# A change to a kernel

A Trainium2 kernel in raw Bass. Each change is traced through the code before it is run; then its result is given, and at the end why.

## The inputs

From the reference program:

~~~python
kernel_name = 'mk_adaln_d1_jaxref_r8_2c10f5'
~~~

The reference program's inputs, by name, type and shape:

~~~text
L0_attn_hidden_states: float32 [16, 256, 128]
L0_attn_Wq: float32 [256, 128]
L0_attn_Wk: float32 [256, 128]
L0_attn_Wv: float32 [128, 128]
L0_attn_Wo: float32 [128, 128]
L0_ffn_Ws: float32 [128, 8]
L0_ffn_bs: float32 [8]
L0_ffn_W1: float32 [8, 128, 512]
L0_ffn_b1: float32 [8, 512]
L0_ffn_W2: float32 [8, 512, 128]
L0_ffn_b2: float32 [8, 128]
L0_c: float32 [16, 128]
L0_wmod: float32 [128, 768]
~~~

## The kernel

This version passes the check below. Parts that the changes do not touch are left out, as marked.

~~~python
import concourse.bass as bass
from concourse import mybir
from contextlib import ExitStack
def adaln_block_kernel(
    nc: bass.Bass,
    x: bass.AP,
    wqk: bass.AP,
    wv: bass.AP,
    wo: bass.AP,
    ws: bass.AP,
    bs: bass.AP,
    w1: bass.AP,
# ... lines 13 to 18 left out
):
# ... lines 20 to 22 left out
    i32 = mybir.dt.int32
# ... lines 24 to 26 left out
    AX = mybir.AxisListType
    P = 128
    NTOK, D = x.shape
    NB = c.shape[0]
    SEQ = NTOK // NB
    NT = NTOK // P
# ... lines 33 to 35 left out
    UT = 4
    UTOK = UT * P
    UNITS = NT // UT
    BK = 64
    NE = ws.shape[1]
# ... lines 41 to 45 left out
    EPS_DEN = 2e-12
    ROW = 2 * D + NE
    NC = 8
    NXG = 5
    NOB = 3
# ... lines 51 to 56 stand in the diff
    W2 = 132
    rows = nc.dram_tensor("token_rows", (NTOK, ROW), fp32).ap()
    modrow = nc.dram_tensor("mod_rows", (4, NB * D), fp32).ap()
    ctx = ExitStack()
    with ctx:
        def sb(name, shape, dt):
            return ctx.enter_context(nc.sbuf_tensor(name, shape, dt))
        def sem(name):
            return ctx.enter_context(nc.semaphore(name))
        xall = sb("xall", [P, NT, D], fp32)
# ... lines 67 to 70 left out
        wqk_sb = sb("wqk_sb", [P, 4, P], fp32)
        wv_sb = sb("wv_sb", [P, 2, PAIRS * HD], fp32)
        wo_sb = sb("wo_sb", [P, D], fp32)
        ident = sb("ident", [P, P], fp32)
        ones_f = sb("ones_f", [P, P], fp32)
        mask = sb("mask", [P, 2, BK], fp32)
        half_neg = sb("half_neg", [P, UT], fp32)
# ... lines 78 to 82 left out
        stats1 = sb("stats1", [P, UT, 6], fp32)
        mom1 = [sb(f"mom1_{p}", [P, UT, 2], fp32) for p in range(2)]
        vare1 = sb("vare1", [P, UT], fp32)
        rstd1 = [sb(f"rstd1_{p}", [P, UT], fp32) for p in range(2)]
        xn1 = sb("xn1", [P, UT, D], fp32)
# ... lines 88 to 103 left out
        iota_i = area_f[:, taken[0]:taken[0] + CT + CAP].bitcast(i32)
        own2 = area_f[:, taken[0] + CT + CAP:taken[0] + CT + CAP + P].rearrange("p (h e c) -> p h e c", h=2, e=NE)
        area_b = area[:, :, :, :].rearrange("p a h t -> p (a h t)")
        p_all = area_f[:, 0:NTOK // 2]
        p_odd = area_f[:, NTOK // 2:NTOK // 2 + NACT]
        pr_rep = area_f[:, NTOK:NTOK + NTOK // 2].rearrange("p (t e c) -> p t e c", t=NT, e=NE)
        hits = area_b[:, 4 * NTOK - NTOK // 2:4 * NTOK]
        signs = area_b[:, 3 * NTOK:3 * NTOK + NACT]
# ... lines 112 to 125 left out
        head_i = sb("head_i", [P, 1], i32)
        head_odd = sb("head_odd", [P, 1], i32)
        head_m = sb("head_m", [P, 2], fp32)
        csum = sb("csum", [P, 4], fp32)
        xc1 = sb("xc1", [P, UT, D], fp32)
        row_i = sb("row_i", [P, 1], i32)
# ... lines 132 to 148 left out
        last_stats = sb("last_stats", [P, 2, 6], fp32)
        last_mom = sb("last_mom", [P, 2, 2], fp32)
        last_vare = sb("last_vare", [P, 2], fp32)
        last_rstd = sb("last_rstd", [P, 2], fp32)
# ... lines 153 to 158 stand in the diff
        sm = sb("sm", [P, NT], fp32)
        rsm = sb("rsm", [P, NT], fp32)
        pr = sb("pr", [P, NE, NT], fp32)
        pr_te = sb("pr_te", [P, NT, NE], fp32)
        cnt = sb("cnt", [P, 1], fp16)
        cnt_s = sb("cnt_s", [P, 1], fp16)
        reached = sb("reached", [P, NE * NC], fp32)
        steps_up = sb("steps_up", [P, 1], fp32)
        delta = sb("delta", [P, 1], i32)
        next_base = sb("next_base", [P, 2], i32)
        base = sb("base", [P, 2], i32)
        digits = sb("digits", [P, len(SHIFTS)], i32)
        part_i = sb("part_i", [P, 1], i32)
        fold = sb("fold", [P, NE * NC], fp16)
        fold_s = sb("fold_s", [P, NE * NC], fp16)
        own = sb("own", [P, NE * NC], fp32)
# ... lines 175 to 179 left out
        after = sb("after", [P, P], bf16)
        slot = sb("slot", [P, CT], fp32)
        slot_i = sb("slot_i", [P, CAP], mybir.dt.int16)
        pick = sb("pick", [P, 2, 4, 2 * NT + 1], bf16)
        pick_t = sb("pick_t", [P, 4, P], bf16)
        at_block = sb("at_block", [P, 1], i32)
        block_first = sb("block_first", [P, 1], fp32)
        n_tile = sb("n_tile", [P, 2, 2], bf16)
        first = sb("first", [P, 2, 2], fp32)
        begun = sb("begun", [P, 4, CAP], bf16)
        low = sb("low", [P, 2, CT, P], bf16)
        inside = sb("inside", [P, NE, CT], fp32)
        idx = sb("idx", [P, NE, CT], i32)
# ... lines 193 to 199 stand in the diff
        s_x1t = sem("second_unit_loaded")
        s_wa = sem("projection_weights_loaded")
        s_wb = sem("output_weights_loaded")
        s_wf = sem("ffn_weights_loaded")
# ... lines 204 to 251 left out
        s_mol = sem("last_moments_ready")
# ... lines 253 to 262 left out
        s_h2t = sem("h2_t_ready")
        s_lgp = sem("logits_psum")
        s_lg = sem("logits_ready")
        s_cb = sem("routing_consts_ready")
# ... lines 267 to 280 stand in the diff
        s_cnt = sem("counted")
        s_cns = sem("signs_summed")
        s_tot = sem("totals_psum")
        s_rch = sem("reached_counted")
# ... lines 285 to 314 left out
        NX = 3
# ... lines 316 to 332 left out
        def _(eng):
# ... lines 334 to 339 left out
            eng.dma_start(wqk_sb[:, :, :], wqk.rearrange("p (g m) -> p g m", g=4)).then_inc(s_wa, 16)
            eng.dma_start(wv_sb[:, :, :], wv.rearrange("p (a m) -> p a m", a=2)).then_inc(s_wa, 16)
            eng.dma_start(xall[:, UT:2 * UT, :], xv[:, UT:2 * UT, :]).then_inc(s_x1t, 16)
            eng.dma_start(wo_sb[:, :], wo).then_inc(s_wb, 16)
            eng.dma_start(ws_sb[:, :], ws).then_inc(s_wb, 16)
            eng.dma_start(bs_sb[:, :], bs.unsqueeze(0).broadcast_to([P, NE])).then_inc(s_wb, 16)
            eng.wait_ge(s_x, 16)
            for n in range(NX - 1):
                t0, t1 = (2 * UT + k * (NT - 2 * UT) // (NX - 1) for k in (n, n + 1))
                eng.dma_start(xall[:, t0:t1, :], xv[:, t0:t1, :]).then_inc(s_x, 16)
# ... lines 350 to 354 left out
            for n, t in enumerate((ga_sb, cb_sb, sb_sb)):
                eng.dma_start(t[:, :, :].rearrange("p b d -> p (b d)"),
                              modrow[n, :].unsqueeze(0).broadcast_to([P, NB * D])).then_inc(s_bc, 16)
# ... lines 358 to 371 left out
            def store_gate(v, bb):
                b = v * 2 + bb
                eng.dma_start(rows[bass.ds(b * SEQ, SEQ), D:2 * D],
                              modrow[3, bass.ds(b * D, D)].unsqueeze(0).broadcast_to([SEQ, D])).then_inc(s_gbrow, 16)
# ... lines 376 to 392 left out
        def _(eng):
# ... lines 394 to 396 left out
            nc.gpsimd.memset(ident[:, :], 0.0).then_inc(s_k0, 1)
# ... lines 398 to 412 left out
            eng.dma_start(b2_sb[:, :, :].rearrange("p e d -> p (e d)"),
                          b2.rearrange("e d -> (e d)").unsqueeze(0).broadcast_to([P, NE * D])).then_inc(s_bias, 16)
            def routing_constants():
# ... lines 416 to 446 left out
                nc.gpsimd.tensor_tensor(fold[:, :], ident[:, 0:P // 2], ident[:, P // 2:P], ALU.add).then_inc(s_ci, 1)
                eng.wait_ge(s_ci, 3)
                nc.gpsimd.tensor_scalar(fold_s[:, :], fold[:, :], -0.5, None, ALU.mult)
                nc.gpsimd.affine_select(out=before32[:, :], in_=blk32[:, :], compare_op=ALU.is_gt, fill=0.0, base=0,
                                        pattern=[[1, P]], channel_multiplier=-1).then_inc(s_cb, 1)
            def rstd(n, s_mo, s_ve, s_rs, mom, vare, rs):
# ... lines 453 to 455 left out
                nc.gpsimd.tensor_scalar(vare, mom[:, :, 1], EPS_LN, None, ALU.add).then_inc(s_ve, 1)
# ... lines 457 to 462 left out
            def residual_add(v, bb):
                eng.wait_ge(s_x1o[bb], 16 * v + 16)
                eng.wait_ge(s_ga, 2 * v + bb + 1)
                t0 = v * UT + 2 * bb
                nc.gpsimd.tensor_tensor(x1[bb][:, :, :], gated[:, :, :], xall[:, bass.ds(t0, 2), :], ALU.add)\
                    .then_inc(s_x1, 1)
            def modulate2(v, bb):
# ... lines 470 to 473 left out
                nc.gpsimd.tensor_tensor(h2c[:, :, :], xn2[:, :, :],
                                        cb_sb[:, bass.ds(b, 1), :].broadcast_to([P, 2, D]), ALU.mult).then_inc(s_h2c, 1)
                eng.wait_ge(s_h2c, n + 2)
                nc.gpsimd.tensor_tensor(h2[bb][:, :, :], h2c[:, :, :],
                                        sb_sb[:, bass.ds(b, 1), :].broadcast_to([P, 2, D]), ALU.add).then_inc(s_h2, 1)
            def normalise1(u, par):
                eng.wait_ge(s_rs1, u + 1)
                wait(eng, s_htp, u)
                per_token = lambda t: t.unsqueeze(2).broadcast_to([P, UT, D])
                nc.gpsimd.tensor_tensor(xc1[:, :, :], xall[:, bass.ds(u * UT, UT), :], per_token(mom1[par][:, :, 0]),
                                        ALU.subtract).then_inc(s_xc1, 1)
                eng.wait_ge(s_xc1, u)
                k = nc.gpsimd.tensor_tensor(xn1[:, :, :], xc1[:, :, :], per_token(rstd1[par][:, :]), ALU.mult)
# ... lines 487 to 489 left out
            def unit(u, par, first, last):
                v = u - 1
                if not last:
                    normalise1(u + 1, 1 - par)
                if first:
# ... lines 495 to 497 left out
                if not first:
# ... lines 499 to 501 left out
                    modulate2(v, 0)
                    rstd2_of(v, 1)
                    modulate2(v, 1)
                if not (isinstance(u, int) and u >= UNITS - 2):
# ... lines 506 to 512 stand in the diff
            eng.wait_ge(s_vel, 1)
            nc.gpsimd.tensor_tensor(last_rstd[:, :], last_vare[:, :], half_neg[:, 0:2], ALU.pow).then_inc(s_rsl, 1)
            def gather(e, j0=0, j1=CT):
                if j0 == 0 and e >= NXG:
# ... lines 517 to 523 left out
            def scatter(e):
                if e:
                    eng.wait_ge(s_sc, 16 * CT * e)
                for j in range(CT):
                    eng.wait_ge(s_o, CT * e + j + 1)
                    eng.indirect_dma_start(out=out[:, :],
                                           out_offset=bass.IndirectOffsetOnAxis(ap=idx[:, e, j:j + 1].bitcast(u32), axis=0),
                                           in_=o_sb[e % NOB][:, j, :], in_offset=None, compute_op=ALU.add)\
# ... lines 532 to 558 left out
        def _(eng):
            eng.dma_start(xall[:, 0:UT, :], x.rearrange("(t p) d -> p t d", p=P)[:, 0:UT, :]).then_inc(s_x, 16)
            eng.wait_ge(s_c, 16)
            nc.scalar.activation(c_exp[:, :], c_sb[:, :], ACT.Exp, scale=-1.0).then_inc(s_mod[0], 1)
            eng.wait_ge(s_const, 1)
            for p in range(2):
                k = nc.scalar.activation(v_bd[p][:, :, :, :].rearrange("p j r d -> p (j r d)")
                                         .rearrange("p (a b) -> p a b", b=P),
                                         ones_f[:, :].unsqueeze(1).broadcast_to([P, 16, P]), ACT.Copy, scale=0.0)
            k.then_inc(s_vz, 1)
            def q_copy(u, g, par):
                eng.wait_ge(s_qp, 2 * u + g + 1)
                nc.scalar.activation(q_sb[par][g], ps[:, B_FR if g else B_F2, :], ACT.Copy).then_inc(s_q, 1)
# ... lines 572 to 585 left out
            def v_copies(u, par):
                eng.wait_ge(s_vp, u + 1)
                for rows_of, at in ((slice(BK, P), HD + 1), (slice(0, BK), 0)):
                    k = nc.scalar.activation(v_bd[par][rows_of, :, :, at:at + HD].rearrange("p j r d -> p (j r) d"),
                                             ps[rows_of, B_F2, :].rearrange("p (a d) -> p a d", d=HD), ACT.Copy)
# ... lines 591 to 605 left out
            def h2_copy(v, bb, bank=B_PO):
                eng.wait_ge(s_h2p, 2 * v + bb + 1)
                nc.scalar.activation(h2_t[:, :], ps[:, bank, 0:SEQ], ACT.Copy).then_inc(s_h2t, 1)
# ... lines 609 to 613 left out
            def unit(u, par, first, last):
                v = u - 1
                square2(u, 0)
                if not first and not (isinstance(u, int) and u == 1):
# ... lines 618 to 623 left out
                if not last:
# ... lines 625 to 628 left out
                if not first:
                    h2_copy(v, 0)
                if not last:
                    q_copy(u + 1, 0, 1 - par)
                    k_copy(u + 1, 1 - par)
                square(u, 1, 1, 0)
                square(u, 1, 1, 1)
# ... lines 636 to 659 stand in the diff
                with nc.allow_low_precision(reason="whole numbers up to 2048 are exact in float16"):
# ... lines 661 to 667 stand in the diff
                eng.wait_ge(s_ptk, h + 1)
                nc.scalar.activation(pick_t[:, h:4:2, 0:P - 1],
                                     ps[:, PRE_BANK[h], 0:2 * P].rearrange("p (a q) -> p a q", a=2)[:, :, 0:P - 1],
                                     ACT.Copy).then_inc(s_pkt, 1)
# ... lines 672 to 678 left out
        def _(eng):
            eng.sem_inc(s_lg, 1)
            nc.vector.memset(begun[:, 0, :], 0.0).then_inc(s_fill, 1)
            eng.wait_ge(s_mod[0], 1)
            nc.vector.tensor_scalar(c_den[:, :], c_exp[:, :], 1.0, None, ALU.add).then_inc(s_mod[1], 1)
            eng.wait_ge(s_mod[1], 1)
            nc.vector.reciprocal(c_sig[:, :], c_den[:, :]).then_inc(s_mod[2], 1)
            eng.wait_ge(s_mod[2], 1)
            nc.vector.tensor_tensor(c_silu[:, :], c_sb[:, :], c_sig[:, :], ALU.mult).then_inc(s_mod[3], 1)
            def moments1(n, par):
                wait(eng, s_mo1, n)
                for t in range(UT):
                    k = nc.vector.bn_stats(stats1[:, t, :],
                                           xall[:, bass.ds(n * UT + t, 1), :].rearrange("p o d -> p (o d)"))
# ... lines 693 to 696 left out
                for t in range(UT):
                    k = nc.vector.bn_aggr(mom1[par][:, t, :], stats1[:, t, :])
                k.then_inc(s_mo1, 1)
            def k_copy(u, par):
# ... lines 701 to 703 left out
                for h in range(2):
                    k = nc.vector.tensor_scalar(k_bd[par][1][:, :, h, :], src, head_m[:, h:h + 1], None, ALU.mult)
                k.then_inc(s_k[1], 1)
            def mask_first(u, qd, bb):
                eng.wait_ge(s_sq, 6 * u + 3 * qd + bb + 2)
                w = wgt[bb]
                m2 = mask[:, :, :].rearrange("p a q -> p (a q)").unsqueeze(1).broadcast_to([P, 4, 2 * BK])
                m1 = mask[:, 0:1, :].broadcast_to([P, 4, BK])
                d = w[:, :, 1, 0:2 * BK]
                nc.vector.scalar_tensor_tensor(d, d, 1.0, m2, ALU.add, ALU.mult)
                d = w[:, :, 0, 0:BK]
                nc.vector.scalar_tensor_tensor(d, d, 1.0, m1, ALU.add, ALU.mult).then_inc(s_mk, 1)
            def mask_2(u, qd):
                eng.wait_ge(s_sq, 6 * u + 3 * qd + 1)
                d = wgt2[qd][:, :, :, 0:BK].rearrange("p c b q -> p (c b) q")
                nc.vector.scalar_tensor_tensor(d, d, 1.0, mask[:, 0:1, :].broadcast_to([P, 8, BK]), ALU.add, ALU.mult)\
                    .then_inc(s_mk, 1)
            def y_out(Q, bb, qd):
                eng.wait_ge(s_pv, Q + 1)
                nc.vector.tensor_scalar(csum[:, 1:4], ps[:, B_PV, SEQ:SEQ + 3], csum[:, 0:1], None, ALU.add).then_inc(s_cs, 1)
# ... lines 724 to 728 left out
            def y_norm(v, bb):
# ... lines 730 to 734 left out
                nc.vector.reciprocal(rec[:, :, :], y_s[:, :, HD:2 * HD + 2:HD + 1]).then_inc(s_rec, 1)
# ... lines 736 to 785 left out
            def logits(v, bb, bank=B_PO):
                swapped = isinstance(v, int) and v == UNITS - 1
                eng.wait_ge(s_lgp, 2 * v + (2 - bb if swapped else bb + 1))
                nc.vector.tensor_tensor(lg[:, :, bass.ds(v * UT + 2 * bb, 2)],
                                        ps[:, bank, SEQ:SEQ + 2 * NE].rearrange("p (t e) -> p e t", t=2),
                                        bs_sb[:, :].unsqueeze(2).broadcast_to([P, NE, 2]), ALU.add).then_inc(s_lg, 1)
# ... lines 792 to 801 left out
            nc.vector.tensor_scalar(head_m[:, 1:2], head_odd[:, :], 1.0 / FD, None, ALU.mult).then_inc(s_hm, 1)
            eng.wait_ge(s_hm, 2)
            nc.vector.tensor_scalar(head_m[:, 0:1], head_m[:, 1:2], -1.0, 1.0, ALU.mult, ALU.add).then_inc(s_hm, 1)
# ... lines 805 to 807 left out
            nc.vector.tensor_scalar(eps_at[:, 1:2], row_i[:, :], 2 * HD + 1, EPS_DEN, ALU.is_equal, ALU.mult).then_inc(s_hm, 1)
            eng.wait_ge(s_hm, 5)
            nc.vector.tensor_tensor(csum[:, 0:1], eps_at[:, 0:1], eps_at[:, 1:2], ALU.add).then_inc(s_hm, 1)
# ... lines 811 to 826 left out
            for h in range(2):
                k = nc.vector.tensor_scalar(k_bd[0][0][:, :, h, :], ps[:, B_FR, :].rearrange("p (b k) -> p b k", k=BK),
                                            head_m[:, h:h + 1], None, ALU.mult)
            k.then_inc(s_k[0], 1)
            def mod_rows():
                eng.wait_ge(s_mod[12], 1)
                nc.vector.tensor_copy(mod_sb[:, :, :].rearrange("b n d -> b (n d)")[:, 0:512], ps[0:NB, B_PO, :])
                nc.vector.tensor_copy(mod_sb[:, :, :].rearrange("b n d -> b (n d)")[:, 512:768], ps[0:NB, B_PV, 0:256])\
                    .then_inc(s_mod[7], 1)
            def gates():
                eng.wait_ge(s_mod[7], 1)
                g = mod_sb[:, 2:6:3, :]
                nc.vector.tensor_scalar(g_sign[:, :, :], g, 0.0, 2.0, ALU.is_ge, ALU.mult)
                nc.vector.scalar_tensor_tensor(g_mag[:, :, :], g, -1.0, g, ALU.mult, ALU.max).then_inc(s_mod[8], 1)
# ... lines 841 to 843 left out
                nc.vector.scalar_tensor_tensor(modout[:, 0:4:3, :], g_sign[:, :, :], 1.0, g_mag[:, :, :],
                                               ALU.subtract, ALU.mult)
                nc.vector.tensor_scalar(modout[:, 1, :], mod_sb[:, 4, :], 1.0, None, ALU.add)
                nc.vector.tensor_copy(modout[:, 2, :], mod_sb[:, 3, :]).then_inc(s_mod[9], 1)
            def unit(u, par, first, last):
# ... lines 849 to 851 left out
                if not first:
# ... lines 853 to 856 left out
                if not first and not (isinstance(u, int) and u == 1):
                    logits(v - 1, 1)
                if first:
                    mod_rows()
                mask_first(u, 0, 0)
                if first:
                    gates()
                if not first:
# ... lines 865 to 871 left out
                if not first:
# ... lines 873 to 875 left out
                if not first:
# ... lines 877 to 879 left out
                if not first:
                    normalise2(v, 1)
                y_out(4 * u + 1, 1, 0)
                if not first:
                    logits(v, 0)
                if not (isinstance(u, int) and u >= UNITS - 2):
# ... lines 886 to 891 stand in the diff
            y_out(4 * v + 2, 0, 1)
            logits(v - 1, 1)
            y_norm(v, 0)
            y_out(4 * v + 3, 1, 1)
# ... lines 896 to 901 stand in the diff
            for t in range(2):
                k = nc.vector.bn_stats(last_stats[:, t, :], x1[1][:, t, :])
            k.then_inc(s_stl, 1)
            eng.wait_ge(s_stl, 1)
            alone(eng)
# ... lines 907 to 912 stand in the diff
            nc.vector.tensor_tensor(h2c[:, :, :], xn2[:, :, :], cb_sb[:, 2 * v:2 * v + 1, :].broadcast_to([P, 2, D]), ALU.mult)\
                .then_inc(s_h2c, 1)
            eng.wait_ge(s_rsl, 1)
            for t in range(2):
                k = nc.vector.tensor_scalar(last_xn2[:, t, :], x1[1][:, t, :], last_mom[:, t, 0:1], last_rstd[:, t:t + 1],
                                            ALU.subtract, ALU.mult)
# ... lines 919 to 921 left out
            nc.vector.tensor_tensor(h2[0][:, :, :], h2c[:, :, :], sb_sb[:, 2 * v:2 * v + 1, :].broadcast_to([P, 2, D]), ALU.add)\
                .then_inc(s_h2, 1)
            eng.wait_ge(s_cb, 2)
            for n, shift in enumerate(SHIFTS):
                k = nc.vector.tensor_scalar(digits[:, n:n + 1], part_i[:, :], NC - 1, shift, ALU.bitwise_and,
# ... lines 927 to 930 left out
            nc.vector.tensor_scalar(block_first[:, :], at_block[:, :], 0.0, -float(NT), ALU.is_equal, ALU.mult)\
                .then_inc(s_bf, 1)
            eng.wait_ge(s_bf, 2)
            nc.vector.tensor_scalar(pick_t[:, 2:4, P - 1:P], block_first[:, :].unsqueeze(1).broadcast_to([P, 2, 1]), 1.0, None,
                                    ALU.add).then_inc(s_bf, 1)
            logits(v, 1, T_BANK)
            logits(v, 0)
            done = [0]
            def link(ins):
                done[0] += 1
# ... lines 941 to 966 stand in the diff
                    eng.wait_ge(s_pex, 2)
                eng.wait_ge(s_bs, n + 2)
                c0 = 0 if last else NACT
                with nc.allow_low_precision(reason="whole numbers up to 2048 are exact in float16"):
                    nc.vector.tensor_scalar(hits[:, c0:], p_all[:, c0:], base[:, 1:2].bitcast(fp32), 0.0, ALU.is_ge, ALU.add,
                                            accum_out=cnt[:, :]).then_inc(s_cnt, 1)
                summed = shift >= 9
                if summed:
                    nc.vector.tensor_scalar(next_base[:, 0:1], base[:, 0:1], -2.0 ** shift, None, ALU.add)
                    nc.vector.scalar_tensor_tensor(next_base[:, 1:2], base[:, 0:1], -2.0 ** shift,
                                                   digits[:, n + 1:n + 2], ALU.add, ALU.add).then_inc(s_nb, 1)
                elif not last:
                    nc.vector.tensor_copy(next_base[:, 0:1], base[:, 0:1])
                    nc.vector.tensor_tensor(next_base[:, 1:2], base[:, 0:1], digits[:, n + 1:n + 2], ALU.bitwise_or)
                eng.wait_ge(s_tot, n + 1)
                nc.vector.scalar_tensor_tensor(reached[:, :], ps[:, 4, 0:NE * NC], float(CAP if last else CAP - NACT),
                                               own[:, :], ALU.is_ge, ALU.mult, accum_out=steps_up[:, :])                    .then_inc(s_rch, 1)
                eng.wait_ge(s_rch, n + 1)
                if summed:
                    eng.wait_ge(s_nb, n + 1)
                    nc.vector.scalar_tensor_tensor(base[:, :], steps_up[:, :].broadcast_to([P, 2]), 2.0 ** shift,
                                                   next_base[:, :], ALU.mult, ALU.add).then_inc(s_bs, 1)
                    continue
                nc.vector.tensor_scalar(delta[:, :], steps_up[:, :], -1.0, 2.0 ** shift, ALU.add, ALU.mult)\
                    .then_inc(s_dl, 1)
                eng.wait_ge(s_dl, n - sum(t >= 9 for t in SHIFTS) + 1)
                if last:
                    nc.vector.tensor_tensor(base[:, 0:1], base[:, 0:1], delta[:, :], ALU.bitwise_or).then_inc(s_bs, 1)
                else:
                    nc.vector.tensor_tensor(base[:, :], next_base[:, :], delta[:, :].broadcast_to([P, 2]),
                                            ALU.bitwise_or).then_inc(s_bs, 1)
            eng.wait_ge(s_bs, len(SHIFTS) + 2)
            nc.vector.tensor_scalar(thr_sel[:, :], sel[:, :], base[:, 0:1].bitcast(fp32), None, ALU.mult)\
                .then_inc(s_ts, 1)
            eng.wait_ge(s_thp, 1)
            for h in range(2):
                thr_b = ps[:, 4, 64 + 4 * h:68 + 4 * h].unsqueeze(2).broadcast_to([P, 4, NT])
                nc.vector.tensor_tensor(pick[:, h, :, 1:NT + 1], pr[:, 4 * h:4 * h + 4, :], thr_b, ALU.is_gt)
                nc.vector.tensor_tensor(pick[:, h, :, NT + 1:2 * NT + 1], pr[:, 4 * h:4 * h + 4, :], thr_b, ALU.is_equal)\
                    .then_inc(s_pick, 1)
            for h in range(2):
                eng.wait_ge(s_fp, h + 1)
                nc.vector.tensor_copy(first[:, h, :], ps[:, FIRST_BANK[h], 0:2]).then_inc(s_first, 1)
                eng.wait_ge(s_first, h + 1)
                for a in range(2):
                    k = nc.vector.tensor_scalar(begun[:, 2 * a + h, :], slot_i[:, :], first[:, h, a:a + 1], None, ALU.is_ge)
                k.then_inc(s_beg, 1)
            def count_inside(e, j0=0, j1=CT):
# ... lines 1015 to 1019 left out
                for j in range(j0, j1):
                    k = nc.vector.tensor_scalar(low[:, e % 2, j, 0:P - 1], ps[:, bank, j * P:(j + 1) * P - 1],
                                                slot[:, j:j + 1], -float(P), ALU.is_le, ALU.add,
# ... lines 1023 to 1030 left out
            nc.vector.scalar_tensor_tensor(idx[:, 0, 0:1], ps[:, SLOT_BANK[4], P - 1:P], float(P), inside[:, 0, 0:1],
                                           ALU.mult, ALU.add).then_inc(s_idx0, 1)
            count_inside(0, 1, CT)
            for e in range(NE):
# ... lines 1035 to 1038 left out
                nc.vector.scalar_tensor_tensor(idx[:, e, j0:], ps[:, SLOT_BANK[e], (j0 + 1) * P - 1:512:P], float(P),
                                               inside[:, e, j0:], ALU.mult, ALU.add).then_inc(s_idx, 1)
# ... lines 1041 to 1045 left out
            for n, (e, j0, j1) in enumerate(PIECES):
# ... lines 1047 to 1051 left out
                for j in range(j0, j1):
# ... lines 1053 to 1059 left out
                    nc.vector.scalar_tensor_tensor(o_sb[e % NOB][:, j, :], o_b[:, j, :],
                                                   g[:, j, 2 * D + e:2 * D + e + 1], g[:, j, D:2 * D],
                                                   ALU.mult, ALU.mult).then_inc(s_o, 1)
# ... lines 1063 to 1065 left out
        def _(eng):
            mm = nc.tensor.matmul
            tr = nc.tensor.transpose
# ... lines 1069 to 1095 left out
            def score(par, qd, bb, key, cc, col):
                t0 = bb * SEQ
                r = slice(2 * FD * cc, 2 * FD * cc + 2 * FD)
                return mm(ps[:, cc, col:col + SEQ - key * BK],
                          k_bd[par][qd][r, 4 * bb + key, :, :].rearrange("p a k -> p (a k)"),
                          q_sb[par][qd][r, t0 + key * BK:t0 + SEQ], start=True, stop=True)
# ... lines 1102 to 1115 left out
            def weighted(u, par, qd, bb):
# ... lines 1117 to 1121 left out
                for j in range(4):
                    for cc in range(4):
                        k = mm(ps[32 * cc:32 * cc + 32, B_PV, j * BK:SEQ + (3 if j < 3 else 0)],
# ... lines 1125 to 1127 left out
            def project_out(v, bb, bank=B_PO):
                eng.wait_ge(s_yd, 2 * v + bb + 1)
                if bb == 0:
                    eng.wait_ge(s_lg, 2 * v + 1)
                elif bank == B_PO:
                    eng.wait_ge(s_ga, 2 * v + 1)
                for t in range(2):
                    k = mm(ps[:, bank, SEQ + t * P:SEQ + (t + 1) * P], y_d[bb][:, t * P:(t + 1) * P], wo_sb[:, :],
                           start=True, stop=True)
                k.then_inc(s_at, 1)
            def to_h2_t(v, bb, last=False):
                if last and bb:
# ... lines 1140 to 1142 left out
                eng.wait_ge(s_ga, 2 * v + (1 if last and bb == 0 else 2))
                if bb and not last:
                    eng.wait_ge(s_lg, 2 * v + 2)
                bank = T_BANK if last and bb else B_PO
                for t in range(2):
                    k = tr(ps[:, bank, t * P:(t + 1) * P], h2[bb][:, t, :], ident[:, :])
                k.then_inc(s_h2pl if last and bb else s_h2p, 1)
            def route(v, bb, bank=B_PO):
                if bank == T_BANK:
# ... lines 1152 to 1154 left out
                h_now = last_h2_t if bank == T_BANK else h2_t
                for t in range(2):
                    k = mm(ps[:, bank, SEQ + t * NE:SEQ + (t + 1) * NE], h_now[:, t * P:(t + 1) * P], ws_sb[:, :],
                           start=True, stop=True)
# ... lines 1159 to 1165 stand in the diff
            eng.wait_ge(s_fill, 1)
            keep_busy(8)
            eng.wait_ge(s_const, 1)
            eng.wait_ge(s_mod[3], 1)
            tr(ps[:, 0, 0:NB], c_silu[:, :], ident[0:NB, 0:NB]).then_inc(s_mod[4], 1)
            eng.wait_ge(s_mod[5], 1)
            eng.wait_ge(s_mod[10], 16)
            mm(ps[:, 0, NB:2 * NB], wmod_sb[:, D:2 * D], c_t[:, :], start=True, stop=True)
            mm(ps[:, 0, 2 * NB:3 * NB], wmod_sb[:, 0:D], c_t[:, :], start=True, stop=True).then_inc(s_mod[6], 1)
# ... lines 1175 to 1182 left out
            def unit(u, par, first, last):
                v = u - 1
                later = not first and not (isinstance(u, int) and u == 1)
# ... lines 1186 to 1188 left out
                if first:
                    mm(ps[0:NB, B_PO, :], c_t[:, :], wmod_sb[:, 0:512], start=True, stop=True)
                    mm(ps[0:NB, B_PV, 0:256], c_t[:, :], wmod_sb[:, 512:768], start=True, stop=True).then_inc(s_mod[12], 1)
# ... lines 1192 to 1198 left out
                if not first:
# ... lines 1200 to 1202 left out
                if first:
                    eng.wait_ge(s_mod[7], 1)
                weighted(u, par, 0, 0)
                if not last:
                    to_h_t(u + 1)
                if not first:
                    project_out(v, 1)
                scores_2(u, par, 1)
                if not last:
# ... lines 1212 to 1214 left out
                if not first:
                    to_h2_t(v, 0)
                if not last:
                    project_k(u + 1, 0)
                scores(u, par, 1, 1)
                if not first:
                    route(v, 0)
                if not last:
# ... lines 1223 to 1232 left out
            keep_warm(3)
            eng.wait_ge(s_ys, 2 * v + 2)
            keep_warm(1)
            eng.wait_ge(s_rec, 2 * v + 2)
            keep_warm(2)
            project_out(v, 1, T_BANK)
            keep_warm(2)
# ... lines 1240 to 1250 stand in the diff
            to_h2_t(v, 0, True)
# ... lines 1252 to 1278 stand in the diff
                if not last:
                    eng.wait_ge(s_cns, n + 1)
# ... lines 1281 to 1286 stand in the diff
            for h in range(2):
                eng.wait_ge(s_pick, h + 1)
                for a in range(2):
                    for q in range(4):
                        k = mm(ps[32 * q:32 * q + 32, NUM_BANK[h], a:a + 1], pick[:, h, q, 1 + 32 * a:33 + 32 * a],
                               upto[:, P - 1:P], start=True, stop=True)
                k.then_inc(s_ntp, 1)
                for a in range(2):
                    for q in range(4):
                        at = ps[32 * q:32 * q + 32, PRE_BANK[h], a * P:(a + 1) * P]
                        mm(at, pick[:, h, q, 1 + 32 * a:33 + 32 * a], upto[:, :], start=True, stop=False)
                        k = mm(at, pick[:, h, q, 32 * a:32 + 32 * a], after[:, :], start=False, stop=True)
# ... lines 1299 to 1301 left out
                mm(ps[:, at, 0:2], before32[:, :], n_tile[:, h, :], start=True, stop=False, skip_group_check=True)
                mm(ps[:, at, 1:2], blk32[:, :], n_tile[:, h, 0:1], start=False, stop=True, skip_group_check=True)\
                    .then_inc(s_fp, 1)
            for h in range(2):
# ... lines 1306 to 1309 left out
                for j in range(CT):
                    for a in range(2):
                        for q in range(4):
                            g = 2 * a + h
                            bank = SLOT_BANK[4 if h == j == q == 0 else 4 * h + q]
                            k = mm(ps[:, bank, j * P:(j + 1) * P],
# ... lines 1316 to 1321 left out
            def to_x_t(n):
# ... lines 1323 to 1331 left out
                for j in range(j0, j1):
                    k = tr(ps[:, 6 + n % 2, j * P:(j + 1) * P], xg[e % NXG][:, j, 0:D], ident[:, :])
                k.then_inc(s_xtp, 1)
            to_x_t(0)
            for n, (e, j0, j1) in enumerate(PIECES):
                eng.wait_ge(s_xt, n + 1)
                for k in range(FC):
# ... lines 1339 to 1342 left out
                    mm(ps[:, k, j0 * P:j1 * P], w1_sb[:, e, k * P:(k + 1) * P], x_t[n % 2][:, j0 * P:j1 * P],
# ... lines 1344 to 1349 left out
                for j in range(j0, j1):
                    if CT * e + j >= 2:
                        eng.wait_ge(s_ob, CT * e + j - 1)
                    for k in range(FC):
                        last = mm(ps[:, 4 + j % 2, j * P:(j + 1) * P], g_sb[:, k, j * P:(j + 1) * P], w2_sb[:, e, k, :],
                                  start=(k == 0), stop=(k == FC - 1))
                    last.then_inc(s_op, 1)
# ... lines 1357 to 1388 left out
~~~

## The check

Each version is built for the chip and then run in the instruction-level simulator with its race detector on. The run must end, and the outputs must be finite and agree with the reference within bounds. A version can fail by a data race, a semaphore race, a deadlock, NaN or inf, wrong values, a read of memory that it has not written, or a refusal by the build. The simulator fills memory that was never written with NaN and refuses most reads of bytes that still belong to an earlier tile.

## Change 1, to the kernel above

~~~diff
--- before.py
+++ after.py
@@ -51,6 +51,8 @@
     PIECES = [(e, 0, CT) for e in range(NE - 1)] + [(NE - 1, 0, 2), (NE - 1, 2, CT)]
     LATE = NXG + 1
     NACT = 1024
+    NA = NT - 2 * UT
+    NODD = NACT // 64
     SHIFTS = [27, 24, 21, 18, 15, 12, 9, 6, 3, 0]
     COL0, COL3, COL1 = 0, 256, 320
     WH = 260
@@ -153,6 +155,9 @@
         last_xn2 = sb("last_xn2", [P, 2, D], fp32)
         last_h2_t = sb("last_h2_t", [P, SEQ], fp32)
         lg = sb("lg", [P, NE, NT], fp32)
+        pair4 = sb("pair4", [P, 4, NA], fp32)
+        pair2 = sb("pair2", [P, 2, NA], fp32)
+        pr_odd = sb("pr_odd", [P, NE, NODD], fp32)
         mx = sb("mx", [P, NT], fp32)
         sh = sb("sh", [P, NE, NT], fp32)
         ex = sb("ex", [P, NE, NT], fp32)
@@ -193,7 +198,7 @@
         o_sb = [sb(f"o_sb{n}", [P, CT, D], fp32) for n in range(NOB)]
         ps = ctx.enter_context(nc.psum_tensor("ps", [P, 8, 512], fp32))
         B_F2, B_PV, B_FR, B_PO = 4, 5, 6, 7
-        T_BANK = 0
+        T_BANK = 6
         SLOT_BANK = [6, 0, 1, 2, 3, 7, 4, 5]
         PRE_BANK, NUM_BANK, FIRST_BANK = [2, 5], [0, 7], [1, 4]
         s_x = sem("x_loaded")
@@ -267,14 +272,27 @@
         s_ci = sem("iota_ready")
         s_bias = sem("ffn_biases_loaded")
         s_blk = sem("quadrant_blocks_ready")
+        s_mxa = sem("early_maximum_step")
+        s_sha = sem("early_logits_shifted")
+        s_exa = sem("early_exp_ready")
+        s_sma = sem("early_sum_step")
+        s_rsa = sem("early_reciprocal")
+        s_pra = sem("early_probs_ready")
+        s_odd = sem("odd_probs_ready")
+        s_repa = sem("early_probs_repeated")
+        s_repo = sem("odd_probs_repeated")
+        s_repl = sem("last_probs_repeated")
+        s_rep2 = sem("first_half_repeated")
+        s_ptpa = sem("early_probs_by_candidate_psum")
+        s_ptpo = sem("odd_probs_by_candidate_psum")
+        s_ptpl = sem("last_probs_by_candidate_psum")
+        s_ptp2 = sem("first_half_by_candidate_psum")
         s_r = sem("routing_vector_step")
         s_sh = sem("logits_shifted")
         s_ex = sem("exp_ready")
         s_pr = sem("probs_ready")
         s_pte = sem("probs_by_token")
         s_pro = sem("probs_stored")
-        s_ptp = sem("probs_by_candidate_psum")
-        s_rep = [sem(f"probs_repeated_{n}") for n in ("first", "second")]
         s_podd = sem("probs_odd_ready")
         s_pall = sem("probs_second_half_ready")
         s_pex = sem("probs_first_half_ready")
@@ -506,7 +524,19 @@
                     rstd1_of(u + 2, par)
             units(eng, unit)
             v = UNITS - 1
+            eng.wait_ge(s_mxa, 1)
+            nc.gpsimd.tensor_tensor(sh[:, :, 0:NA], lg[:, :, 0:NA], mx[:, 0:NA].unsqueeze(1).broadcast_to([P, NE, NA]),
+                                    ALU.subtract).then_inc(s_sha, 1)
+            eng.wait_ge(s_exa, 1)
+            nc.gpsimd.tensor_tensor(pair4[:, :, :], ex[:, 0:4, 0:NA], ex[:, 4:8, 0:NA], ALU.add).then_inc(s_sma, 1)
+            eng.wait_ge(s_sma, 1)
+            nc.gpsimd.tensor_tensor(pair2[:, :, :], pair4[:, 0:2, :], pair4[:, 2:4, :], ALU.add).then_inc(s_sma, 1)
+            eng.wait_ge(s_sma, 2)
+            nc.gpsimd.tensor_tensor(sm[:, 0:NA], pair2[:, 0, :], pair2[:, 1, :], ALU.add).then_inc(s_sma, 1)
             residual_add(v, 0)
+            eng.wait_ge(s_rsa, 1)
+            nc.gpsimd.tensor_tensor(pr[:, :, 0:NA], ex[:, :, 0:NA], rsm[:, 0:NA].unsqueeze(1).broadcast_to([P, NE, NA]),
+                                    ALU.mult).then_inc(s_pra, 1)
             rstd2_of(v, 0)
             eng.wait_ge(s_mol, 1)
             nc.gpsimd.tensor_scalar(last_vare[:, :], last_mom[:, :, 1], EPS_LN, None, ALU.add).then_inc(s_vel, 1)
@@ -636,24 +666,37 @@
                 if not last:
                     v_copies(u + 1, 1 - par)
             units(eng, unit)
+            eng.wait_ge(s_sha, 1)
+            nc.scalar.activation(ex[:, :, 0:NA], sh[:, :, 0:NA], ACT.Exp).then_inc(s_exa, 1)
             h2_copy(UNITS - 2, 1)
+            def repeat(t0, t1, of):
+                return nc.scalar.activation(pr_rep[:, t0:t1, :, :],
+                                            of[:, :, t0:t1].rearrange("p e t -> p t e").unsqueeze(3)
+                                            .broadcast_to([P, t1 - t0, NE, NC]), ACT.Copy)
+            eng.wait_ge(s_pra, 1)
+            repeat(NODD, NA, pr).then_inc(s_repa, 1)
+            eng.wait_ge(s_ptpa, 1)
+            nc.scalar.activation(p_all[:, NACT:NACT + 512], ps[:, 2, :], ACT.Copy).then_inc(s_pall, 1)
+            eng.wait_ge(s_odd, 1)
+            for n in range(2):
+                repeat(NODD // 2 * n, NODD // 2 * (n + 1), pr_odd).then_inc(s_repo, 1)
+            nc.scalar.activation(pr_te[:, 0:NA, :].rearrange("p t e -> p e t"), pr[:, :, 0:NA], ACT.Copy)
             eng.wait_ge(s_h2pl, 1)
             nc.scalar.activation(last_h2_t[:, :], ps[:, T_BANK, 0:SEQ], ACT.Copy).then_inc(s_h2tl, 1)
             h2_copy(UNITS - 1, 0)
+            for n in range(2):
+                eng.wait_ge(s_ptpo, n + 1)
+                nc.scalar.activation(p_odd[:, 512 * n:512 * n + 512], ps[:, n, :], ACT.Copy).then_inc(s_podd, 1)
             eng.wait_ge(s_cb, 2)
             eng.wait_ge(s_sh, 1)
-            nc.scalar.activation(ex[:, :, :], sh[:, :, :], ACT.Exp).then_inc(s_ex, 1)
+            nc.scalar.activation(ex[:, :, NA:NT], sh[:, :, NA:NT], ACT.Exp).then_inc(s_ex, 1)
             eng.wait_ge(s_pr, 1)
-            nc.scalar.activation(pr_rep[:, NT // 2:NT, :, :],
-                                 pr[:, :, NT // 2:NT].rearrange("p e t -> p t e").unsqueeze(3)
-                                 .broadcast_to([P, NT // 2, NE, NC]), ACT.Copy).then_inc(s_rep[1], 1)
-            nc.scalar.activation(pr_te[:, :, :].rearrange("p t e -> p e t"), pr[:, :, :], ACT.Copy).then_inc(s_pte, 1)
+            nc.scalar.activation(pr_te[:, NA:NT, :].rearrange("p t e -> p e t"), pr[:, :, NA:NT], ACT.Copy).then_inc(s_pte, 1)
             eng.wait_ge(s_pte, 1)
             with nc.allow_non_contiguous_dma(reason="eight probabilities a token"):
                 eng.dma_start(rows[:, 2 * D:ROW].rearrange("(t p) e -> p t e", p=P), pr_te[:, :, :]).then_inc(s_pro, 16)
-            for n in range(2, 4):
-                eng.wait_ge(s_ptp, n + 1)
-                nc.scalar.activation(p_all[:, 512 * n:512 * n + 512], ps[:, n, :], ACT.Copy).then_inc(s_pall, 1)
+            eng.wait_ge(s_ptpl, 1)
+            nc.scalar.activation(p_all[:, NACT + 768:NACT + 1024], ps[:, 4, 256:512], ACT.Copy).then_inc(s_pall, 1)
             for n in range(len(SHIFTS) - 1):
                 eng.wait_ge(s_podd, 2)
                 eng.wait_ge(s_bs, n + 2)
@@ -661,7 +704,10 @@
                     nc.scalar.activation(signs, p_odd, ACT.Sign, scale=-1.0, bias=base[:, 1:2].bitcast(fp32),
                                          accum_out=cnt_s[:, :]).then_inc(s_cns, 1)
                 if n < 2:
-                    nc.scalar.activation(p_all[:, 512 * n:512 * n + 512], ps[:, n, :], ACT.Copy).then_inc(s_pex, 1)
+                    repeat(NODD // 2 * n, NODD // 2 * (n + 1), pr).then_inc(s_rep2, 1)
+                elif n < 4:
+                    eng.wait_ge(s_ptp2, n - 1)
+                    nc.scalar.activation(p_all[:, 512 * n - 1024:512 * n - 512], ps[:, n - 2, :], ACT.Copy).then_inc(s_pex, 1)
             for h in range(2):
                 eng.wait_ge(s_ntp, h + 1)
                 nc.scalar.activation(n_tile[:, h, :], ps[:, NUM_BANK[h], 0:2], ACT.Copy).then_inc(s_nt, 1)
@@ -886,6 +932,10 @@
                     if first:
                         eng.wait_ge(s_x, 16 * NX)
                     moments1(u + 2, par)
+                if last:
+                    eng.wait_ge(s_lg, 2 * v + 1)
+                    nc.vector.tensor_reduce(mx[:, 0:NA], lg[:, :, 0:NA].rearrange("p e t -> p t e"), AX.X, ALU.max)\
+                        .then_inc(s_mxa, 1)
                 mask_first(u, 1, 1)
             units(eng, unit)
             v = UNITS - 1
@@ -896,6 +946,8 @@
             gate(v, 0)
             y_norm(v, 1)
             moments2(v, 0)
+            eng.wait_ge(s_sma, 3)
+            nc.vector.reciprocal(rsm[:, 0:NA], sm[:, 0:NA]).then_inc(s_rsa, 1)
             gate(v, 1, T_BANK)
             last_residual(v)
             eng.wait_ge(s_x1l, 1)
@@ -907,6 +959,9 @@
             for t in range(2):
                 k = nc.vector.bn_aggr(last_mom[:, t, :], last_stats[:, t, :])
             k.then_inc(s_mol, 1)
+            eng.wait_ge(s_pra, 1)
+            nc.vector.tensor_scalar(pr_odd[:, :, :].bitcast(i32), pr[:, :, 0:NODD].bitcast(i32), 1, None, ALU.bitwise_or)\
+                .then_inc(s_odd, 1)
             normalise2(v, 0)
             eng.wait_ge(s_h2o[0], 16 * v + 16)
             eng.wait_ge(s_xn2, 2 * v + 1)
@@ -941,26 +996,26 @@
                 ins.then_inc(s_r, 1)
                 eng.wait_ge(s_r, done[0])
             eng.wait_ge(s_lg, 2 * UNITS + 1)
-            link(nc.vector.tensor_reduce(mx[:, :], lg[:, :, :].rearrange("p e t -> p t e"), AX.X, ALU.max))
-            nc.vector.tensor_tensor(sh[:, :, :], lg[:, :, :], mx[:, :].unsqueeze(1).broadcast_to([P, NE, NT]),
+            link(nc.vector.tensor_reduce(mx[:, NA:NT], lg[:, :, NA:NT].rearrange("p e t -> p t e"), AX.X, ALU.max))
+            nc.vector.tensor_tensor(sh[:, :, NA:NT], lg[:, :, NA:NT], mx[:, NA:NT].unsqueeze(1).broadcast_to([P, NE, NT - NA]),
                                     ALU.subtract).then_inc(s_sh, 1)
-            eng.wait_ge(s_ex, 1)
-            link(nc.vector.tensor_reduce(sm[:, :], ex[:, :, :].rearrange("p e t -> p t e"), AX.X, ALU.add))
-            link(nc.vector.reciprocal(rsm[:, :], sm[:, :]))
-            nc.vector.tensor_tensor(pr[:, :, :], ex[:, :, :], rsm[:, :].unsqueeze(1).broadcast_to([P, NE, NT]),
-                                    ALU.mult).then_inc(s_pr, 1)
             eng.wait_ge(s_bs, 1)
             nc.vector.memset(base[:, 0:1], 0)
             nc.vector.tensor_copy(base[:, 1:2], digits[:, 0:1]).then_inc(s_bs, 1)
+            eng.wait_ge(s_ex, 1)
+            link(nc.vector.tensor_reduce(sm[:, NA:NT], ex[:, :, NA:NT].rearrange("p e t -> p t e"), AX.X, ALU.add))
+            link(nc.vector.reciprocal(rsm[:, NA:NT], sm[:, NA:NT]))
+            nc.vector.tensor_tensor(pr[:, :, NA:NT], ex[:, :, NA:NT], rsm[:, NA:NT].unsqueeze(1).broadcast_to([P, NE, NT - NA]),
+                                    ALU.mult).then_inc(s_pr, 1)
             eng.wait_ge(s_pr, 1)
-            nc.vector.tensor_copy(pr_rep[:, 0:NT // 2, :, :],
-                                  pr[:, :, 0:NT // 2].rearrange("p e t -> p t e").unsqueeze(3)
-                                  .broadcast_to([P, NT // 2, NE, NC])).then_inc(s_rep[0], 1)
             for n in range(2):
-                eng.wait_ge(s_ptp, n + 1)
-                nc.vector.tensor_scalar(p_odd[:, 512 * n:512 * n + 512].bitcast(i32), ps[:, n, :].bitcast(i32), 1, None,
-                                        ALU.bitwise_or).then_inc(s_podd, 1)
-            eng.wait_ge(s_pall, 2)
+                t0 = NA + n * UT
+                nc.vector.tensor_copy(pr_rep[:, t0:t0 + UT, :, :],
+                                      pr[:, :, t0:t0 + UT].rearrange("p e t -> p t e").unsqueeze(3)
+                                      .broadcast_to([P, UT, NE, NC])).then_inc(s_repl, 1)
+            eng.wait_ge(s_ptpl, 1)
+            nc.vector.tensor_copy(p_all[:, NACT + 512:NACT + 768], ps[:, 3, 0:256]).then_inc(s_pall, 1)
+            eng.wait_ge(s_pall, 3)
             for n, shift in enumerate(SHIFTS):
                 last = n == len(SHIFTS) - 1
                 if last:
@@ -1159,7 +1214,10 @@
                 k.then_inc(s_lgp, 1)
             def keep_warm(n):
                 for i in range(n):
-                    mm(ps[:, 1, 0:P], wqk_sb[:, 0, :], wqk_sb[:, 1, :], start=True, stop=True)
+                    mm(ps[:, B_PV, 0:P], wqk_sb[:, 0, :], wqk_sb[:, 1, :], start=True, stop=True)
+            def by_candidate(i):
+                return tr(ps[:, 4 if i >= 14 else i // 4, i % 4 * P:(i % 4 + 1) * P],
+                          pr_rep[:, 2 * i:2 * i + 2, :, :].rearrange("p t e c -> p (t e c)"), ident[:, :])
             def keep_busy(n):
                 for i in range(n):
                     mm(ps[:, B_PV, :], begun[:, 0, 0:P], begun[:, 0, :], start=True, stop=True)
@@ -1240,11 +1298,20 @@
             eng.wait_ge(s_ga, 2 * v + 2)
             keep_warm(1)
             eng.wait_ge(s_x1l, 1)
+            keep_warm(2)
+            eng.wait_ge(s_repa, 1)
+            for i in range(8, 12):
+                k = by_candidate(i)
+            k.then_inc(s_ptpa, 1)
+            eng.wait_ge(s_mol, 1)
             keep_warm(3)
-            eng.wait_ge(s_mol, 1)
-            keep_warm(4)
             eng.wait_ge(s_rsl, 1)
-            keep_warm(2)
+            for i in range(8):
+                if i % 4 == 0:
+                    eng.wait_ge(s_repo, i // 4 + 1)
+                k = by_candidate(i)
+                if i % 4 == 3:
+                    k.then_inc(s_ptpo, 1)
             eng.wait_ge(s_xnl, 1)
             keep_warm(3)
             to_h2_t(v, 1, True)
@@ -1252,27 +1319,22 @@
             route(v, 1, T_BANK)
             route(v, 0)
             eng.wait_ge(s_lg, 2 * UNITS + 1)
-            keep_warm(2)
+            keep_warm(1)
             eng.wait_ge(s_r, 1)
             keep_warm(1)
             eng.wait_ge(s_sh, 1)
-            keep_warm(4)
+            keep_warm(3)
             eng.wait_ge(s_ex, 1)
-            keep_warm(2)
+            keep_warm(1)
             eng.wait_ge(s_r, 2)
             keep_warm(1)
             eng.wait_ge(s_r, 3)
             keep_warm(1)
-            eng.wait_ge(s_pr, 1)
-            keep_warm(2)
-            eng.wait_ge(s_pr, 1)
-            for i in range(NT // 2):
-                if i % 8 == 0:
-                    eng.wait_ge(s_rep[i // 8], 1)
-                k = tr(ps[:, i // 4, i % 4 * P:(i % 4 + 1) * P],
-                       pr_rep[:, 2 * i:2 * i + 2, :, :].rearrange("p t e c -> p (t e c)"), ident[:, :])
-                if i % 4 == 3:
-                    k.then_inc(s_ptp, 1)
+            for i in range(12, 16):
+                if i % 2 == 0:
+                    eng.wait_ge(s_repl, i // 2 - 5)
+                k = by_candidate(i)
+            k.then_inc(s_ptpl, 1)
             eng.wait_ge(s_cb, 2)
             for n in range(len(SHIFTS)):
                 last = n == len(SHIFTS) - 1
@@ -1281,6 +1343,11 @@
                     mm(ps[:, 4, 0:NE * NC], cnt_s[:, 0:1].broadcast_to([P, P]), fold_s[:, :], start=True, stop=False)
                 eng.wait_ge(s_cnt, n + 1)
                 mm(ps[:, 4, 0:NE * NC], cnt[:, 0:1].broadcast_to([P, P]), fold[:, :], start=last, stop=True)                    .then_inc(s_tot, 1)
+                if n < 2:
+                    eng.wait_ge(s_rep2, n + 1)
+                    for i in range(4 * n, 4 * n + 4):
+                        k = by_candidate(i)
+                    k.then_inc(s_ptp2, 1)
             eng.wait_ge(s_ts, 1)
             mm(ps[:, 4, 64:64 + NE], ones_f[:, :], thr_sel[:, :], start=True, stop=True).then_inc(s_thp, 1)
             eng.wait_ge(s_bf, 3)
~~~

### Trace

**1. Hunks, in order.**
- Constants: NA = NT-2*UT, NODD = NACT//64.
- SBUF: pair4, pair2, pr_odd.
- T_BANK goes from 0 to 6.
- Fifteen early/odd/last semaphores are added; s_ptp and s_rep go.
- Pool tail: early shift, pair sums, early pr.
- ACT tail: early Exp, `repeat`, copies from banks 2, 0, 1, 4, then the search loop with s_rep2 and s_pex.
- DVE: early maximum, rsm, pr_odd, late softmax for tiles NA:NT, pr_rep for the last tiles, p_all from bank 3.
- PE: keep_warm moves from bank 1 to B_PV (5); `by_candidate` in four groups.

**2. Sizes.** The old loop `range(NT // 2)` filled banks 0 to 3, four blocks each, so NT = 32, NTOK = 4096, UNITS = 8, NA = 24, NODD = 16. In area_f: p_all is 0:2048, p_odd 2048:3072, pr_rep 4096:6144. signs begins at 16-bit column 12288, which is float 6144, just past pr_rep. No overlap among these. New SBUF is (96+48+128)*4 = 1088 bytes per partition; the total cannot be formed from the printed lines.

**3. Early maximum.** Does `wait_ge(s_lg, 2 * v + 1)` cover lg tiles 0:24? In the last unit v = 6, so the value is 13: one initial `sem_inc` plus twelve logits of units 0 to 5. All come from DVE in order, the thirteenth being logits(5,1). Tiles 0:24 are exactly units 0 to 5. Closed.

**4. Pool chain.** s_mxa 1, sh, s_sha; ACT Exp, s_exa; pair4 (s_sma 1), pair2 (2), sm (3). All operands are SBUF, so GpSimd may take them. DVE waits s_sma 3, writes rsm, increments s_rsa; Pool then writes pr[0:24] and s_pra. Is there a cycle? DVE reaches the reciprocal after moments2(v,0), which needs residual_add(v,0); Pool issues that before waiting s_rsa. Closed by that order.

**5. Odd values.** pr_odd is an int32 OR on SBUF after `wait_ge(s_pra, 1)`. An fp32 transpose writes its input dtype uncast, as the Trainium skill's PSUM page states, so the low bit survives to bank 0/1 and the ACT copy. Sign still never sees equality. The pairwise sum changes rounding only slightly.

**6. by_candidate trips.** i = 8..11 go to bank 2, after s_repa (tiles 16:24); ACT reads after s_ptpa into p_all 1024:1536. i = 0..3 wait s_repo 1, i = 4..7 wait 2; banks 0 and 1 are read after s_ptpo 1 and 2. i = 12: 12//2-5 = 1, tiles 24:28; i = 14: 2, tiles 28:32. Blocks 12 and 13 land in bank 3 columns 0:256; 14 and 15 in bank 4 columns 256:512. DVE reads bank 3 and ACT bank 4 after s_ptpl; s_pall reaches 3. The ranges join exactly.

**7. Bank 4 against totals.** Could the n = 0 totals matmul write bank 4 while ACT reads columns 256:512? PE first waits s_cns 1; that Sign follows the bank 4 copy on ACT's strict FIFO. Closed.

**8. Second pass.** ACT n = 0 and 1 rewrite pr_rep 0:8 and 8:16. Their earlier readers finished at s_ptpo, which ACT waited on. PE waits s_rep2 1 and 2, transposes into banks 0 and 1 again, and ACT at n = 2, 3 waits s_ptp2 1, 2. Its earlier reads of those banks precede s_rep2. DVE's final trip waits s_pex 2. PE's added wait at n = 0 is only on ACT's repeat, queued right after Sign 0, so there is no cycle.

**9. Tail deadlock.** ACT waits s_ptpa (PE after s_x1l), then s_odd (DVE after s_mol and s_pra), then s_h2pl (PE after s_xnl). PE's s_repo wait needs s_odd; DVE reaches it before normalise2(v,0). Pool emits s_pra before rstd2_of(v,0) and s_vel. s_r still receives three links and PE waits 1, 2, 3. s_bs keeps its count after the move. No cycle found.

**10. Area early.** pr_rep used to be written after ACT's `wait_ge(s_cb, 2)`; now it is written before. iota_i and own2 share the area. Pool's visible tail up to `def gather` contains no routing_constants call, so it lies earlier in Pool's program, ahead of s_pra. What else is carved from the area is left out; attention of the last unit has ended by s_rsa, since y_norm(v,1) precedes it on DVE.

**11. T_BANK = 6.** project_out(v,1,6) writes columns 256:512. Bank 6 last served q_copy and the k projection for unit 7, long consumed by its scores. The transposes to 0:256 come after s_xnl, and the route and logits pair keeps its semaphores. Closed.

**12. keep_warm in B_PV.** The new body is `mm(ps[:, B_PV, 0:P], ...)`. Bank 5 holds the output of weighted, columns 0:259, read by y_out: `eng.wait_ge(s_pv, Q + 1)`, then a read of `ps[:, B_PV, SEQ:SEQ + 3]` and further lines. The last y_out is `y_out(4 * v + 3, 1, 1)`, issued on DVE after y_norm(v,0).

The first printed call after the PE units is `keep_warm(3)`, standing before `eng.wait_ge(s_ys, 2 * v + 2)`. Which earlier wait orders it after that y_out? project_out(v,0) must precede gate(v,0). Its waits are `s_yd, 2 * v + 1`, the result of y_norm(v,0), and `s_lg, 2 * v + 1` = 15, logits(6,1). Both are met before y_out(4v+3) on DVE.

So after s_yd 15, PE can run two projections and go on to keep_warm(3) while DVE is still in y_out(4v+3). With bank 1 this was harmless, because scores had been read by then. With bank 5, keep_warm overwrites columns 0:128 of the last weighted output before or during its read.

The PE lines just before (1223 to 1232) are left out. A wait there on that y_out's completion would close it; none is printed, and the old bank needed none.

**13. Same fault as a bank hazard.** Even with disjoint columns, a TensorE write and a VectorE read in one bank and quadrant collide by the PSUM page. keep_warm spans all four quadrants. The later calls, after s_ys 2v+2, are safe because the last y_out has finished.

**14. Weighing.** The softmax split, candidate banks and search overlap all trace clean; among them the riskiest, bank 4, is closed by s_cns. The open fault is keep_warm(3) in bank 5 against the last y_out, with no printed wait between them. The forecast is a data race on PSUM bank 5 in the last unit's tail, with doubt because the unseen lines could hold the missing wait.

Verdict before the run: it fails with a data race (chance of passing: 45 in 100).

### Result

The version passed the check. It also gave the right result on a Trainium2 chip.

## Why change 1 passed

A near version failed with a data race:

~~~text
PsumBankConflict: PSUM bank conflict (core 0): Activation READ(ps) and the earlier DVE READ(ps) both use PSUM bank 3, partitions 0-31, and nothing orders them: the earlier instruction is DVE instruction #480 and engine Activation is only synchronized with DVE instructions through #479.
Prior Instruction I-2365 : DVE TensorCopy wait:S[last_probs_by_candidate_psum]>=1 out=[dt.float32@area_set+1536:[[16384, 128], [1, 256]]] in=[dt.float32@ps_set+1536:[[4096, 128], [1, 256]]]  update:S[probs_second_half_ready]++1
[cut]
~~~

From that version to this one:

~~~diff
--- before.py
+++ after.py
@@ -697,5 +697,5 @@
                 eng.dma_start(rows[:, 2 * D:ROW].rearrange("(t p) e -> p t e", p=P), pr_te[:, :, :]).then_inc(s_pro, 16)
             eng.wait_ge(s_ptpl, 1)
-            nc.scalar.activation(p_all[:, NACT + 768:NACT + 1024], ps[:, 3, 256:512], ACT.Copy).then_inc(s_pall, 1)
+            nc.scalar.activation(p_all[:, NACT + 768:NACT + 1024], ps[:, 4, 256:512], ACT.Copy).then_inc(s_pall, 1)
             for n in range(len(SHIFTS) - 1):
                 eng.wait_ge(s_podd, 2)
@@ -1217,5 +1217,5 @@
                     mm(ps[:, B_PV, 0:P], wqk_sb[:, 0, :], wqk_sb[:, 1, :], start=True, stop=True)
             def by_candidate(i):
-                return tr(ps[:, i // 4, i % 4 * P:(i % 4 + 1) * P],
+                return tr(ps[:, 4 if i >= 14 else i // 4, i % 4 * P:(i % 4 + 1) * P],
                           pr_rep[:, 2 * i:2 * i + 2, :, :].rearrange("p t e c -> p (t e c)"), ident[:, :])
             def keep_busy(n):
~~~

The easiest place to break was the last four candidate blocks. DVE and Activation both wait only for `eng.wait_ge(s_ptpl, 1)` and then copy out, with nothing between them.

In the near version all four blocks went to bank 3. DVE read `ps[:, 3, 0:256]` and Activation read `ps[:, 3, 256:512]`. The message names that pair: DVE instruction #480 (I-2365, writing `area_set+1536`, which is `p_all[:, NACT + 512:NACT + 768]`) against an Activation READ of bank 3. Disjoint columns do not help. The PSUM page of the Trainium skill says two engines collide by bank and 32-partition quadrant, reads against reads included, and the message applies that rule.

Here `4 if i >= 14 else i // 4` sends blocks 14 and 15 to bank 4, and Activation reads `ps[:, 4, 256:512]`. DVE has bank 3 alone.

Bank 4 also receives the totals. The copy into `p_all[:, NACT + 768:NACT + 1024]` is one of three increments behind DVE's `eng.wait_ge(s_pall, 3)`. DVE's first count follows it, and PE's closing totals matmul waits `s_cnt`; the opening one waits `s_cns`, set by the Sign that Activation runs after its copy. So the totals come after that read.

The bank 5 warm-up raised no race in the run; which line orders it is not printed.

The trace in hindsight. Step 12 went wrong. It took `keep_warm(3)` into `B_PV` to overlap `y_out(4 * v + 3, 1, 1)`, and argued that "none is printed, and the old bank needed none". That turned an unprinted wait into evidence of a missing one. It also assumed that `project_out(v, 0)` comes just ahead of the call and that `s_yd` is met by `y_norm(v, 0)` alone; neither is printed. The printed lines support only an open question, not a forecast above even odds. The race detector reported nothing there, so the passing version does not have the fault; step 13 states the bank rule correctly, but its use against this call falls with step 12, and so does what step 14 calls "the open fault".

Step 6 set down "DVE reads bank 3 and ACT bank 4" without asking why the split is needed. Both sides wait on the same `s_ptpl`, so one bank would have conflicted, by the rule step 13 itself cites.

Step 7 reached a true end but leaned on queue order; `eng.wait_ge(s_pall, 3)` followed by `s_cnt` is a second link, through a completion semaphore, before the closing totals matmul.

To carry over. Where a change lets two engines drain PSUM after the same semaphore, check that they read different banks (or quadrants), since disjoint columns of one bank still conflict. An ordering whose lines are not printed is an open question, not a found race.
